# A change to a kernel

A Trainium2 kernel in raw Bass. Each change is traced through the code before it is run; then its result is given, and at the end why.

## The inputs

From the reference program:

~~~python
kernel_name = 'mk_adj_ffn_d1_adj_r2_e019e5'
_drawn_inputs = setup_inputs
def setup_inputs(seed: int=0):
    np.random.seed(seed)
    _w = jnp.asarray
    def _rec_inputs():
        import jax
        import jax.numpy as jnp
        _gk = jax.random.key(seed)
        x = -0.0005207 + 1.001 * jax.random.normal(jax.random.fold_in(_gk, 1), (8192, 128), jnp.float32)
        _a = jax.random.bernoulli(jax.random.fold_in(_gk, 2), 0.000488281, (8192, 8192))
        _a = jnp.logical_or(_a, jnp.swapaxes(_a, -1, -2))
        _a = jnp.logical_or(_a, jnp.eye(8192, dtype=bool))
        _af = _a.astype(jnp.float32)
        _af = _af * jax.random.uniform(jax.random.fold_in(_gk, 3), (8192, 8192), jnp.float32, 0.05, 1)
        adj = _af
        return (x, adj)
    x, adj = _rec_inputs()
    def _L0_gnn_setup():
        import jax, jax.numpy as jnp
        import numpy as np
        N = 4096
        F_IN = 128
        F_OUT = 128
        key = jax.random.key(seed)
        k1, k2, k3 = jax.random.split(key, 3)
        H = jax.random.normal(k1, (N, F_IN), dtype=jnp.float32)
        A_tilde = jax.random.uniform(k2, (N, N), dtype=jnp.float32)
        limit = np.sqrt(6.0 / (F_IN + F_OUT)).astype(np.float32)
        W = jax.random.uniform(k3, (F_IN, F_OUT), dtype=jnp.float32, minval=-limit, maxval=limit)
        return {'H': H, 'A_tilde': A_tilde, 'W': W}
    _L0_gnn_all = _L0_gnn_setup()
    _L0_gnn_in = {k: v for k, v in _L0_gnn_all.items() if k in ('W',)}
    del _L0_gnn_all
    def _L0_ffn_setup():
        import jax, jax.numpy as jnp
        import numpy as np
        B, K, D = (256, 16, 128)
        E = 32
        H = int(D * 0.25)
        key = jax.random.key(seed)
        ks = jax.random.split(key, 7)
        d_rs = D ** (-0.5)
        h_rs = H ** (-0.5)
        x = jax.random.normal(ks[0], (B, K, D), dtype=jnp.float32)
        router_w = jax.random.uniform(ks[1], (E, D), jnp.float32, -d_rs, d_rs)
        router_b = jax.random.uniform(ks[2], (E,), jnp.float32, -d_rs, d_rs)
        W1 = jax.random.uniform(ks[3], (E, D, H), jnp.float32, -h_rs, h_rs)
        b1 = jax.random.uniform(ks[4], (E, H), jnp.float32, -h_rs, h_rs)
        W2 = jax.random.uniform(ks[5], (E, H, D), jnp.float32, -d_rs, d_rs)
        b2 = jax.random.uniform(ks[6], (E, D), jnp.float32, -d_rs, d_rs)
        return {'x': x, 'router_w': router_w, 'router_b': router_b, 'W1': W1, 'b1': b1, 'W2': W2, 'b2': b2}
    _L0_ffn_all = _L0_ffn_setup()
    _L0_ffn_in = {k: v for k, v in _L0_ffn_all.items() if k in ('router_w', 'router_b', 'W1', 'b1', 'W2', 'b2')}
    del _L0_ffn_all
    return {'x': x, 'adj': adj, 'L0_gnn_W': _L0_gnn_in['W'], 'L0_ffn_router_w': _L0_ffn_in['router_w'], 'L0_ffn_router_b': _L0_ffn_in['router_b'], 'L0_ffn_W1': _L0_ffn_in['W1'], 'L0_ffn_b1': _L0_ffn_in['b1'], 'L0_ffn_W2': _L0_ffn_in['W2'], 'L0_ffn_b2': _L0_ffn_in['b2']}
def setup_inputs(seed=0):
    import zlib
    import numpy as np
    out = dict(_drawn_inputs(seed))
    spreads = {}
    factors = {'L0_ffn_b1': 4.286}
    for name, (base, spread) in spreads.items():
        noise = np.random.default_rng([zlib.crc32(name.encode()), seed]).standard_normal(out[name].shape)
        drawn = base * np.exp(spread * noise) if base else spread * noise
        out[name] = jnp.asarray(drawn.astype(out[name].dtype))
    for name, factor in factors.items():
        out[name] = (out[name] * factor).astype(out[name].dtype)
    return out
~~~

## The kernel

This version passes the check below.

~~~python
from contextlib import ExitStack
import concourse.bass as bass
from concourse import mybir
def gnn_ffn_kernel(nc, x, adj, gnn_w, router_w, router_b, w1, b1, w2, b2, out):
    F32, BF16 = mybir.dt.float32, mybir.dt.bfloat16
    ALU, ACT, AX = mybir.AluOpType, mybir.ActivationFunctionType, mybir.AxisListType
    N, D = x.shape
    E, _, HID = w1.shape
    P = 128
    SQ = 32
    A = B = P // SQ
    G = A * B
    ROWS = G * SQ
    STRIPS = N // ROWS
    TQ = 4
    QS = STRIPS // TQ
    HB = B // 2
    CW = HB * TQ * SQ
    KEEP = [4] * 4 + [3] * 7 + [2] * 5
    EC = P // HID
    SLICES = E // EC
    EPS = 1e-5
    BIG = 1e30
    RAW = 3
    SLOTS = 20
    SLOTS2 = 13
    BANKS1, BANKS2 = 5, 4
    ACT_GROUPS = 11
    LOOK = 10
    SLACK = 6
    LATE = 4
    def kept(s, t):
        return t <= s + KEEP[s]
    chunks1 = [(s, q, h) for s in range(STRIPS) for q in reversed(range(QS)) for h in range(2)]
    order2 = [s for s in reversed(range(STRIPS)) if not kept(s, STRIPS - 1)]
    chunks2 = [(s, q, h) for s in order2 for q in range(QS) if not kept(s, TQ * q + TQ - 1) for h in range(2)]
    chunks = chunks1 + chunks2
    def pieces_of(n):
        s, q, h = chunks[n]
        return [(s, t, h) for t in range(TQ * q, TQ * q + TQ) if kept(s, t) == (n < len(chunks1))]
    turned_order = [p for n in range(len(chunks)) for p in pieces_of(n)]
    landed = {p: i for i, p in enumerate(turned_order)}
    left = {s: [p for p in turned_order if p[0] == s and p[1] < s] for s in range(STRIPS)}
    column = {s: [(r, s, h) for r in range(s + 1) if kept(r, s) for h in range(2)] for s in range(STRIPS)}
    phase1 = [p for s in range(STRIPS) for p in left[s] + column[s]]
    phase2 = turned_order[len(phase1):]
    product = phase1 + phase2
    N1 = len(phase1)
    place = {p: i for i, p in enumerate(product)}
    def ends(part):
        found = {}
        for p in part:
            found[p[0]] = (found.get(p[0], (p,))[0], p)
        return found
    opens = {f for part in (phase1, phase2) for f, _ in ends(part).values()}
    done_1 = {s: place[l] + 1 for s, (_, l) in ends(phase1).items()}
    done_2 = {s: place[l] + 1 for s, (_, l) in ends(phase2).items()}
    closes = {l for part in (phase1, phase2) for _, l in ends(part).values()}
    before = {s: place[(left[s] + column[s])[max(0, len(left[s]) - LATE)]] for s in range(STRIPS)}
    slots = [("turned", k, len(product)) for k in range(SLOTS)]
    slots += [("g", s, before[s]) for s in range(0, STRIPS, 2)]
    slots += [("prod", s, done_1[s]) for s in range(0, STRIPS, 2)]
    slot_of, slot_free = {}, {}
    last = dict.fromkeys(slots, -1)
    reached = 0
    for i, p in enumerate(turned_order):
        while landed[product[reached]] < i:
            reached += 1
        free = [k for k in slots if place[p] < k[2] and (i < N1 or k[1] < SLOTS2)]
        k = min(free, key=lambda k: (0, k[2]) if last[k] < reached - SLACK else (1, last[k]))
        slot_of[p], slot_free[p] = k, last[k] + 1
        last[k] = place[p]
    saved_1 = {s: s + 1 for s in range(STRIPS)}
    saved_2 = {s: STRIPS + 1 + i for i, s in enumerate(order2)}
    save_at = {}
    for s in range(STRIPS):
        save_at.setdefault(max(t for t in range(STRIPS) if kept(s, t)) + 1, []).append(s)
    ffn = [s for s in range(STRIPS) if s not in order2] + order2
    start = [(len(phase2) - 1) * n // (STRIPS - 1) for n in range(STRIPS)]
    STEP = (0, 3, 5, 7, 9)
    for n, s in enumerate(ffn):
        assert s not in order2 or start[n] >= done_2[s] - 1 - N1
    steps_at = {}
    QUARTERS = 4
    for n in range(STRIPS):
        if 0 < n < STRIPS:
            steps_at.setdefault(start[n], []).append(("emit", n - 1))
        for k, d in enumerate(STEP[:4]):
            steps_at.setdefault(start[n] + d, []).append((("message", "flip", "route", "choose")[k], n))
        for c in range(QUARTERS):
            steps_at.setdefault(start[n] + STEP[4], []).append(("experts", n, c))
    end = len(phase2) - 1
    assert start[-1] == end and start[-2] + STEP[3] < end
    for i in [i for i in steps_at if i >= start[-2] + STEP[4]]:
        del steps_at[i]
    m, n = STRIPS - 2, STRIPS - 1
    steps_at[end] = [("message", n), ("experts", m, 0), ("experts", m, 1), ("flip", n), ("experts", m, 2),
                     ("route", n), ("experts", m, 3), ("choose", n), ("emit", m)]
    steps_at[end] += [("experts", n, c) for c in range(QUARTERS)] + [("emit", n)]
    steps_at[start[-2] + STEP[0]] = [("emit", m - 1), ("message", m)]
    TAIL = end + 1
    adj_v = adj.rearrange("(q g t r) c -> q t r g c", q=QS, g=G, t=TQ, r=SQ)
    x_v = x.rearrange("(q a b t r) f -> q t a r b f", q=QS, a=A, b=B, t=TQ, r=SQ)
    out_v = out.rearrange("(q a b t r) f -> q t a r b f", q=QS, a=A, b=B, t=TQ, r=SQ)
    ctx = ExitStack()
    with ctx:
        def sb(name, shape, dt=F32):
            return ctx.enter_context(nc.sbuf_tensor(name, shape, dt))
        def sem(name):
            return ctx.enter_context(nc.semaphore(name))
        raw = sb("raw", [P, RAW, G, CW])
        turned = sb("turned", [P, SLOTS, HB, ROWS])
        g = sb("g", [P, STRIPS, B, D])
        prod = sb("prod", [P, STRIPS, ROWS])
        rowscale = sb("rowscale", [P, STRIPS, B])
        root = sb("root", [P, B])
        part = sb("part", [P, 2, G, 2 * QS])
        part_q = sb("part_q", [P, G])
        ident = sb("ident", [P, P])
        quads = sb("quads", [P, A, SQ])
        eps = sb("eps", [P, 1])
        w_sb = sb("w_sb", [P, D])
        rw_nat = sb("rw_nat", [E, D])
        rw_t = sb("rw_t", [P, E])
        rb = sb("rb", [P, E])
        b1_nat = sb("b1_nat", [SLICES, P])
        b1_t = sb("b1_t", [P, SLICES])
        b2_sb = sb("b2_sb", [3 * E, D])
        b2_rest = sb("b2_rest", [3 * E, D])
        b2_part = sb("b2_part", [3 * E, 3, D], BF16)
        b2_sum = sb("b2_sum", [3 * E, D], BF16)
        off = sb("off", [E, E, HID], BF16)
        count = sb("count", [P, B, E])
        xs = sb("xs", [P, 2, B, D])
        stats = sb("stats", [P, B, 6])
        mv = sb("mv", [P, B, 2])
        rstd = sb("rstd", [P, 2, B])
        y_t1 = sb("y_t1", [P, B * P])
        best = sb("best", [P, B])
        first = sb("first", [P, B])
        def spare(k, at, size):
            return turned[:, SLOTS2 + k, :, :].rearrange("p b r -> p (b r)")[:, at:at + size]
        w1_sb = spare(0, 0, E * HID).rearrange("p (e h) -> p e h", e=E)
        w2_sb = spare(1, 0, SLICES * D).rearrange("p (c d) -> p c d", c=SLICES)
        hid = spare(2, 0, 2 * B * P).rearrange("p (k r) -> p k r", k=2)
        x1 = spare(3, 0, 2 * B * D).rearrange("p (k b d) -> p k b d", k=2, b=B)
        y_t = [y_t1[:, :], spare(4, 0, B * P)]
        y = spare(6, 0, B * D).rearrange("p (b d) -> p b d", b=B)
        hot_t = [spare(5, k * B * P // 2, B * P // 2).bitcast(BF16)[0:3 * E, :] for k in range(2)]
        logit, hit = (spare(4, B * P + k * B * E, B * E).rearrange("p (b e) -> p b e", b=B) for k in range(2))
        onehot = spare(5, B * P, 3 * B * E).rearrange("p (b k e) -> p b k e", b=B, k=3)
        def slot(p):
            kind, k, _ = slot_of[p]
            if kind == "turned":
                return turned[:, k, :, :]
            return prod[:, k:k + HB, :] if kind == "prod" else g[:, k:k + HB, :, :].rearrange("p k b d -> p k (b d)")
        banks = [ctx.enter_context(nc.psum_tensor(f"bank{i}", [P, 512], F32)) for i in range(8)]
        open_1, open_2 = banks[0:4] + banks[6:7], banks[0:4]
        pz = banks[4:6]
        po = banks[6]
        pm = banks[7]
        raw_in = [sem(f"raw_in{i}") for i in range(RAW)]
        raw_summed = sem("raw_summed")
        raw_by_act = sem("raw_by_act")
        piece_turned = sem("piece_turned")
        piece_used = sem("piece_used")
        prod_saved = sem("prod_saved")
        const_pool = sem("const_pool")
        const_dma = sem("const_dma")
        experts_in = sem("experts_in")
        const_turned = sem("const_turned")
        const_kept = sem("const_kept")
        x_in = [sem(f"x_in{i}") for i in range(2)]
        norm_var = sem("norm_var")
        norm_root = sem("norm_root")
        ln_ready = sem("ln_ready")
        ln_turned = sem("ln_turned")
        ln_t_kept = sem("ln_t_kept")
        xw_ready = sem("xw_ready")
        sums_part = sem("sums_part")
        sums_full = sem("sums_full")
        sums_root = sem("sums_root")
        g_ready = sem("g_ready")
        dve_chain = sem("dve_chain")
        b2_split = sem("b2_split")
        f_prod_turned = sem("f_prod_turned")
        f_msg = sem("f_msg")
        f_y = sem("f_y")
        f_y_turned = sem("f_y_turned")
        f_y_t = sem("f_y_t")
        f_logits = sem("f_logits")
        f_onehot = sem("f_onehot")
        f_hot_turned = sem("f_hot_turned")
        f_hot = sem("f_hot")
        f_z = sem("f_z")
        f_hid = sem("f_hid")
        f_o_part = sem("f_o_part")
        f_ffn_t = sem("f_ffn_t")
        f_out_turned = sem("f_out_turned")
        f_res = sem("f_res")
        stored = [sem(f"stored{i}") for i in range(2)]
        def as_read(bank):
            return bank[:, :].rearrange("p (a b r) -> p a b r", a=A, b=B)
        def by_share(v):
            return v.rearrange("p (b a r) -> p a b r", a=A, b=B)
        CONST_DMAS = 7
        CHUNK_IN = 16 * A
        block = ctx.enter_context(nc.Block())
        @block.sync
        def _(sp):
            for n, (s, q, h) in enumerate(chunks):
                if n >= RAW:
                    m = n - RAW
                    if pieces_of(m):
                        sp.wait_ge(piece_turned, landed[pieces_of(m)[-1]] + 1)
                    else:
                        sp.wait_ge(raw_summed, m + 1)
                    if m < len(chunks1):
                        sp.wait_ge(raw_by_act, ACT_GROUPS * (m + 1))
                for a in range(A):
                    col = (q * A + a) * 2 * CW + h * CW
                    sp.dma_start(raw[SQ * a:SQ * a + SQ, n % RAW, :, :],
                                 adj_v[s // TQ, s % TQ, :, :, col:col + CW]).then_inc(raw_in[n % RAW], 16)
        @block.gpsimd
        def _(pool):
            pool.memset(ident[:, :], 0.0).then_inc(const_pool, 1)
            pool.memset(quads[:, :, :], 0.0).then_inc(const_pool, 1)
            pool.memset(off[:, :, :], 0.0).then_inc(const_pool, 1)
            pool.memset(eps[:, :], EPS).then_inc(const_pool, 1)
            pool.wait_ge(const_pool, 4)
            pool.iota(count[:, :, :], pattern=[[0, B], [1, E]], base=-E, channel_multiplier=0,
                      allow_small_or_imprecise_dtypes=True).then_inc(const_pool, 1)
            pool.affine_select(out=ident[:, :], in_=ident[:, :], compare_op=ALU.not_equal, fill=1.0, base=0,
                               pattern=[[-1, P]], channel_multiplier=1).then_inc(const_pool, 1)
            pool.affine_select(out=off[:, :, :], in_=off[:, :, :], compare_op=ALU.is_equal, fill=-BIG, base=0,
                               pattern=[[1, E], [0, HID]], channel_multiplier=-1).then_inc(const_pool, 1)
            for a in range(A):
                pool.affine_select(out=quads[:, :, :], in_=quads[:, :, :], compare_op=ALU.not_equal, fill=1.0,
                                   base=-SQ * a, pattern=[[0, A], [-1, SQ]], channel_multiplier=1)\
                    .then_inc(const_pool, 1)
                pool.wait_ge(const_pool, 8 + a)
            def load_x(k, s):
                if 2 <= k < STRIPS + 2:
                    pool.wait_ge(ln_turned, k - 1)
                elif k >= 2:
                    pool.wait_ge(f_y, k - 1 - STRIPS)
                for a in range(A):
                    pool.dma_start(xs[SQ * a:SQ * a + SQ, k % 2, :, :], x_v[s // TQ, s % TQ, a])\
                        .then_inc(x_in[k % 2], 16)
            for s in range(STRIPS):
                load_x(s, s)
            load_x(STRIPS, ffn[0])
            pool.wait_ge(piece_used, N1)
            pool.dma_start(w1_sb, w1.rearrange("e d h -> d e h")).then_inc(experts_in, 16)
            pool.dma_start(w2_sb, w2.rearrange("(c e) h d -> (e h) c d", e=EC)).then_inc(experts_in, 16)
            for n in range(STRIPS):
                if n + 1 < STRIPS:
                    load_x(STRIPS + n + 1, ffn[n + 1])
                s = ffn[n]
                pool.wait_ge(f_res, n + 1)
                for a in range(A):
                    pool.dma_start(out_v[s // TQ, s % TQ, a], x1[SQ * a:SQ * a + SQ, n % 2, :, :])\
                        .then_inc(stored[n % 2], 16)
            for i in range(2):
                pool.wait_ge(stored[i], STRIPS // 2 * A * 16)
        @block.scalar
        def _(act):
            act.dma_start(w_sb[:, :], gnn_w).then_inc(const_dma, 16)
            act.dma_start(rw_nat[:, :], router_w).then_inc(const_dma, 16)
            act.dma_start(b1_nat[:, :], b1.rearrange("(c e) h -> c (e h)", e=EC)).then_inc(const_dma, 16)
            for k in range(3):
                act.dma_start(b2_sb[E * k:E * k + E, :], b2).then_inc(const_dma, 16)
            act.dma_start(rb[:, :], router_b.rearrange("(o e) -> o e", o=1).broadcast_to((P, E)))\
                .then_inc(const_dma, 16)
            act.wait_ge(const_turned, 1)
            nc.scalar.activation(rw_t[:, :], pm[:, 0:E], ACT.Copy)
            nc.scalar.activation(b1_t[:, :], pm[:, E:E + SLICES], ACT.Copy).then_inc(const_kept, 1)
            act.wait_ge(const_pool, 4)
            def norm_root_(k):
                act.wait_ge(norm_var, k + 1)
                if k >= 2:
                    act.wait_ge(ln_ready if k <= STRIPS else f_y,
                                k - 1 if k <= STRIPS else k - 1 - STRIPS)
                nc.scalar.activation(rstd[:, k % 2, :], mv[:, :, 1], ACT.Sqrt, bias=eps[:, 0:1])\
                    .then_inc(norm_root, 1)
            def turned_ln(s):
                act.wait_ge(ln_turned, s + 1)
                if s >= 1:
                    act.wait_ge(xw_ready, s)
                nc.scalar.activation(y_t[0], pz[0][:, :], ACT.Copy).then_inc(ln_t_kept, 1)
            def save(s):
                act.wait_ge(piece_used, done_1[s])
                nc.scalar.activation(by_share(prod[:, s, :]), as_read(open_1[s % BANKS1]), ACT.Copy).then_inc(prod_saved, 1)
            discard = [pm[:, i * CW:i * CW + CW] for i in range(2)]
            act.wait_ge(const_kept, 1)
            norm_root_(0)
            for n, (s, q, h) in enumerate(chunks1):
                act.wait_ge(raw_in[n % RAW], CHUNK_IN * (n // RAW + 1))
                if h == 0 and q == QS - 1 and s >= 2:
                    act.wait_ge(sums_part, s - 1)
                for i in range(ACT_GROUPS):
                    k = ACT_GROUPS * n + i
                    if k >= 2:
                        act.wait_ge(raw_by_act, k - 1)
                    nc.scalar.activation(discard[k % 2], raw[:, n % RAW, i, :], ACT.Copy,
                                         accum_out=part[:, s % 2, i, 2 * q + h:2 * q + h + 1])\
                        .then_inc(raw_by_act, 1)
                if h == 1 and q == QS - 1 and s + 1 < STRIPS:
                    norm_root_(s + 1)
                if h == 0 and q == 1:
                    turned_ln(s)
                    for r in save_at.get(s, []):
                        save(r)
                if h == 1 and q == 0:
                    act.wait_ge(sums_full, s + 1)
                    for a in range(A):
                        ins = nc.scalar.activation(root[SQ * a:SQ * a + SQ, :],
                                                   pz[0][SQ * a:SQ * a + SQ, B * a:B * a + B], ACT.Sqrt)
                    ins.then_inc(sums_root, 1)
            for r in save_at[STRIPS]:
                save(r)
            def message(n):
                s = ffn[n]
                act.wait_ge(f_prod_turned, n + 1)
                if n >= 2:
                    act.wait_ge(stored[n % 2], n // 2 * A * 16)
                for b in range(B):
                    ins = nc.scalar.activation(x1[:, n % 2, b, :], pm[:, b * D:b * D + D], ACT.Relu,
                                               scale=rowscale[:, s, b:b + 1])
                ins.then_inc(f_msg, 1)
                norm_root_(STRIPS + n)
            def flip(n):
                act.wait_ge(f_y_turned, n + 1)
                nc.scalar.activation(y_t[n % 2], pm[:, :], ACT.Copy).then_inc(f_y_t, 1)
            def choose(n):
                act.wait_ge(f_hot_turned, n + 1)
                nc.scalar.activation(hot_t[n % 2], pm[0:3 * E, :], ACT.Copy).then_inc(f_hot, 1)
            def experts(n, quarter):
                for c in range(2 * quarter, 2 * quarter + 2):
                    k = SLICES * n + c
                    act.wait_ge(f_z, k + 1)
                    if k >= 2:
                        act.wait_ge(f_o_part, k - 1)
                    nc.scalar.activation(hid[:, k % 2, :], pz[(c + 1) % 2][:, :], ACT.Relu, bias=b1_t[:, c:c + 1])\
                        .then_inc(f_hid, 1)
                if quarter == QUARTERS - 1:
                    act.wait_ge(f_o_part, SLICES * (n + 1))
                    nc.scalar.activation(prod[:, ffn[n], :], po[:, :], ACT.Relu).then_inc(f_ffn_t, 1)
            for i in range(TAIL):
                for what, *n in steps_at.get(i, []):
                    if what == "message":
                        message(*n)
                    elif what == "flip":
                        flip(*n)
                    elif what == "choose":
                        choose(*n)
                    elif what == "experts":
                        experts(*n)
        @block.vector
        def _(dve):
            links = [0]
            def chain(ins):
                links[0] += 1
                ins.then_inc(dve_chain, 1)
                dve.wait_ge(dve_chain, links[0])
            def layer_norm(k, src, dst, done):
                for b in range(B):
                    ins = nc.vector.bn_stats(stats[:, b, :], src[:, b, :])
                chain(ins)
                for b in range(B):
                    ins = nc.vector.bn_aggr(mv[:, b, :], stats[:, b, :])
                ins.then_inc(norm_var, 1)
                dve.wait_ge(norm_root, k + 1)
                chain(nc.vector.reciprocal(rstd[:, k % 2, :], rstd[:, k % 2, :]))
                for b in range(B):
                    ins = nc.vector.tensor_scalar(dst[:, b, :], src[:, b, :], mv[:, b, 0:1], rstd[:, k % 2, b:b + 1],
                                                  ALU.subtract, ALU.mult)
                ins.then_inc(done, 1)
            def norm_x(s):
                dve.wait_ge(x_in[s % 2], 64 * (s // 2 + 1))
                layer_norm(s, xs[:, s % 2, :, :], xs[:, s % 2, :, :], ln_ready)
            def turn(n):
                for p in pieces_of(n):
                    if slot_free[p] > 0:
                        dve.wait_ge(piece_used, slot_free[p])
                    src = raw[:, n % RAW, :, :].rearrange("p g (b t c) -> p g b t c", b=HB, t=TQ)
                    dst = slot(p).rearrange("p b (g r) -> p g b r", r=SQ)
                    nc.vector.transpose(dst, src[:, :, :, p[1] % TQ, :]).then_inc(piece_turned, 1)
            def finish_sums(s):
                dve.wait_ge(sums_root, s + 1)
                chain(nc.vector.reciprocal(rowscale[:, s, :], root[:, :]))
                dve.wait_ge(xw_ready, s + 1)
                nc.vector.tensor_tensor(g[:, s, :, :], pz[1][:, :].rearrange("p (b f) -> p b f", b=B),
                                        rowscale[:, s, :].unsqueeze(2).broadcast_to((P, B, D)),
                                        ALU.mult).then_inc(g_ready, 1)
            dve.wait_ge(const_dma, 16 * CONST_DMAS)
            chain(nc.vector.tensor_copy(b2_part[:, 0, :], b2_sb[:, :]))
            chain(nc.vector.tensor_tensor(b2_rest[:, :], b2_sb[:, :], b2_part[:, 0, :], ALU.subtract))
            chain(nc.vector.tensor_copy(b2_part[:, 1, :], b2_rest[:, :]))
            chain(nc.vector.tensor_tensor(b2_rest[:, :], b2_rest[:, :], b2_part[:, 1, :], ALU.subtract))
            chain(nc.vector.tensor_copy(b2_part[:, 2, :], b2_rest[:, :]))
            for k in range(3):
                ins = nc.vector.tensor_copy(b2_sum[E * k:E * k + E, :], b2_part[E * k:E * k + E, k, :])
            ins.then_inc(b2_split, 1)
            norm_x(0)
            for n, (s, q, h) in enumerate(chunks1):
                dve.wait_ge(raw_in[n % RAW], CHUNK_IN * (n // RAW + 1))
                nc.vector.tensor_reduce(part[:, s % 2, ACT_GROUPS:G, 2 * q + h], raw[:, n % RAW, ACT_GROUPS:G, :],
                                        AX.X, ALU.add).then_inc(raw_summed, 1)
                if h == 1 and q == 0:
                    dve.wait_ge(raw_summed, n + 1)
                    dve.wait_ge(raw_by_act, ACT_GROUPS * (n + 1))
                    if s >= 1:
                        dve.wait_ge(sums_full, s)
                    nc.vector.tensor_reduce(part_q[:, :], part[:, s % 2, :, :], AX.X, ALU.add)\
                        .then_inc(sums_part, 1)
                turn(n)
                if h == 1 and q == 0:
                    finish_sums(s)
                if h == 1 and q == QS - 1 and s + 1 < STRIPS:
                    norm_x(s + 1)
            def turn_chunk(n):
                dve.wait_ge(raw_in[n % RAW], CHUNK_IN * (n // RAW + 1))
                turn(n)
            def merge(s):
                dve.wait_ge(piece_used, done_2[s])
                dve.wait_ge(prod_saved, STRIPS)
                nc.vector.tensor_tensor(by_share(prod[:, s, :]), as_read(open_2[s % BANKS2]),
                                        by_share(prod[:, s, :]), ALU.add).then_inc(prod_saved, 1)
            def message(n):
                k = STRIPS + n
                dve.wait_ge(x_in[k % 2], 64 * (k // 2 + 1))
                dve.wait_ge(f_msg, n + 1)
                chain(nc.vector.tensor_tensor(x1[:, n % 2, :, :], xs[:, k % 2, :, :], x1[:, n % 2, :, :], ALU.add))
                if n >= 1:
                    dve.wait_ge(f_y_turned, n)
                layer_norm(k, x1[:, n % 2, :, :], y, f_y)
            def route(n):
                def wide(v):
                    return v.unsqueeze(2).broadcast_to((P, B, E))
                dve.wait_ge(f_logits, n + 1)
                chain(nc.vector.tensor_tensor(logit[:, :, :], pm[:, 0:B * E].rearrange("p (b e) -> p b e", b=B),
                                              rb[:, :].unsqueeze(1).broadcast_to((P, B, E)), ALU.add))
                chain(nc.vector.tensor_reduce(best[:, :], logit[:, :, :], AX.X, ALU.max))
                chain(nc.vector.tensor_tensor(hit[:, :, :], logit[:, :, :], wide(best[:, :]), ALU.is_equal))
                chain(nc.vector.tensor_tensor(hit[:, :, :], hit[:, :, :], count[:, :, :], ALU.mult))
                chain(nc.vector.tensor_reduce(first[:, :], hit[:, :, :], AX.X, ALU.min))
                if n >= 1:
                    dve.wait_ge(f_hot_turned, n)
                nc.vector.tensor_tensor(onehot, count[:, :, :].unsqueeze(2).broadcast_to((P, B, 3, E)),
                                        first[:, :].unsqueeze(2).unsqueeze(3).broadcast_to((P, B, 3, E)),
                                        ALU.is_equal)\
                    .then_inc(f_onehot, 1)
            def emit(n):
                dve.wait_ge(f_out_turned, n + 1)
                nc.vector.tensor_tensor(x1[:, n % 2, :, :], pz[0][:, :].rearrange("p (b f) -> p b f", b=B),
                                        x1[:, n % 2, :, :], ALU.add).then_inc(f_res, 1)
            todo = list(range(len(chunks1), len(chunks)))
            for i in range(TAIL):
                while todo and landed[pieces_of(todo[0])[-1]] - N1 < i + LOOK:
                    turn_chunk(todo.pop(0))
                if i < len(phase2) and phase2[i] in closes:
                    merge(phase2[i][0])
                for what, *n in steps_at.get(i, []):
                    if what == "message":
                        message(*n)
                    elif what == "route":
                        route(*n)
                    elif what == "emit":
                        emit(*n)
        @block.tensor
        def _(pe):
            pe.wait_ge(const_pool, 11)
            pe.wait_ge(const_dma, 16 * CONST_DMAS)
            nc.tensor.transpose(pm[:, 0:E], rw_nat[:, :], ident[0:E, 0:E])
            nc.tensor.transpose(pm[:, E:E + SLICES], b1_nat[:, :], ident[0:SLICES, 0:SLICES])\
                .then_inc(const_turned, 1)
            pe.wait_ge(const_kept, 1)
            def multiply(p):
                s, t, h = p
                pe.wait_ge(piece_turned, landed[p] + 1)
                if place[p] < N1:
                    bank = open_1[s % BANKS1]
                    if p in opens and s >= BANKS1:
                        pe.wait_ge(prod_saved, saved_1[s - BANKS1])
                else:
                    bank = open_2[s % BANKS2]
                    if p in opens:
                        earlier = [saved_2[r] for r in order2 if r % BANKS2 == s % BANKS2 and r > s]
                        pe.wait_ge(prod_saved, max(earlier, default=STRIPS))
                for b in range(HB):
                    ins = nc.tensor.matmul(bank[:, :], g[:, t, HB * h + b, :], slot(p)[:, b, :],
                                           start=(b == 0 and p in opens), stop=(b == HB - 1 and p in closes))
                ins.then_inc(piece_used, 1)
            def turn_ln(s):
                pe.wait_ge(ln_ready, s + 1)
                if s >= 1:
                    pe.wait_ge(sums_root, s)
                for b in range(B):
                    ins = nc.tensor.transpose(pz[0][:, b * P:b * P + P], xs[:, s % 2, b, :], ident[:, :])
                ins.then_inc(ln_turned, 1)
            def times_w(s):
                pe.wait_ge(ln_t_kept, s + 1)
                if s >= 1:
                    pe.wait_ge(g_ready, s)
                for b in range(B):
                    ins = nc.tensor.matmul(pz[1][:, b * D:b * D + D], y_t[0][:, b * P:b * P + P], w_sb[:, :],
                                           start=True, stop=True)
                ins.then_inc(xw_ready, 1)
            def sum_quads(s):
                pe.wait_ge(sums_part, s + 1)
                nc.tensor.matmul(pz[0][:, 0:G], quads[:, :, :], part_q[:, :], start=True, stop=True)\
                    .then_inc(sums_full, 1)
            turn_ln(0)
            for s in range(STRIPS):
                late = max(0, len(left[s]) - LATE)
                for p in left[s][:late]:
                    multiply(p)
                times_w(s)
                sum_quads(s)
                for p in left[s][late:]:
                    multiply(p)
                pe.wait_ge(g_ready, s + 1)
                for p in column[s]:
                    multiply(p)
                if s + 1 < STRIPS:
                    turn_ln(s + 1)
            def message(n):
                s = ffn[n]
                pe.wait_ge(prod_saved, saved_2.get(s, STRIPS))
                if n >= 1:
                    pe.wait_ge(f_hot, n)
                for b in range(B):
                    ins = nc.tensor.transpose(pm[:, b * D:b * D + D], prod[:, s, b * P:b * P + P], ident[:, :])
                ins.then_inc(f_prod_turned, 1)
            def flip(n):
                pe.wait_ge(f_y, n + 1)
                pe.wait_ge(f_msg, n + 1)
                for b in range(B):
                    ins = nc.tensor.transpose(pm[:, b * P:b * P + P], y[:, b, :], ident[:, :])
                ins.then_inc(f_y_turned, 1)
            def route(n):
                pe.wait_ge(f_y_t, n + 1)
                for b in range(B):
                    ins = nc.tensor.matmul(pm[:, b * E:b * E + E], y_t[n % 2][:, b * P:b * P + P], rw_t[:, :],
                                           start=True, stop=True)
                ins.then_inc(f_logits, 1)
            def choose(n):
                pe.wait_ge(f_onehot, n + 1)
                for b in range(B):
                    ins = nc.tensor.transpose(pm[0:3 * E, b * P:b * P + P], onehot[:, b, :, :], ident[:, :])
                ins.then_inc(f_hot_turned, 1)
            def experts(n, quarter):
                def hidden(c):
                    k = SLICES * n + c
                    if k == 0:
                        pe.wait_ge(experts_in, 32)
                    if c == 0:
                        pe.wait_ge(f_hot, n + 1)
                    if c == 1 and n >= 1:
                        pe.wait_ge(f_res, n)
                    if k >= 2:
                        pe.wait_ge(f_hid, k - 1)
                    bank = pz[(c + 1) % 2]
                    nc.tensor.matmul(bank[:, :], w1_sb[:, EC * c:EC * c + EC, :], y_t[n % 2],
                                     start=True, stop=False)
                    nc.tensor.matmul(bank[:, :], off[:, EC * c:EC * c + EC, :], hot_t[n % 2][0:E, :],
                                     start=False, stop=True).then_inc(f_z, 1)
                def output(c):
                    k = SLICES * n + c
                    if c == 0:
                        if n == 0:
                            pe.wait_ge(b2_split, 1)
                        else:
                            pe.wait_ge(f_ffn_t, n)
                        nc.tensor.matmul(po[:, :], b2_sum[:, :], hot_t[n % 2], start=True, stop=False)
                    pe.wait_ge(f_hid, k + 1)
                    nc.tensor.matmul(po[:, :], w2_sb[:, c, :], hid[:, k % 2, :], start=False,
                                     stop=(c == SLICES - 1)).then_inc(f_o_part, 1)
                for c in range(2 * quarter, 2 * quarter + 2):
                    hidden(c)
                    if c > 0:
                        output(c - 1)
                if quarter == QUARTERS - 1:
                    output(SLICES - 1)
            def emit(n):
                pe.wait_ge(f_ffn_t, n + 1)
                for b in range(B):
                    ins = nc.tensor.transpose(pz[0][:, b * P:b * P + P], prod[:, ffn[n], b * P:b * P + P], ident[:, :])
                ins.then_inc(f_out_turned, 1)
            for i in range(TAIL):
                if i < len(phase2):
                    multiply(phase2[i])
                for what, *n in steps_at.get(i, []):
                    {"message": message, "flip": flip, "route": route, "choose": choose,
                     "experts": experts, "emit": emit}[what](*n)
_INS = ["x", "adj", "L0_gnn_W", "L0_ffn_router_w", "L0_ffn_router_b", "L0_ffn_W1", "L0_ffn_b1", "L0_ffn_W2",
        "L0_ffn_b2"]
def kernel(**inputs):
    import numpy as np
    import concourse.bacc as bacc
    from concourse.bass_utils import run_bass_kernel_spmd
    nc = bacc.Bacc("TRN2", target_bir_lowering=False, num_devices=1)
    arrays, args = {}, []
    for name in _INS:
        a = np.ascontiguousarray(inputs[name])
        arrays[f"in_{name}"] = a
        args.append(nc.dram_tensor(f"in_{name}", a.shape, mybir.dt.from_np(a.dtype), kind="ExternalInput").ap())
    shape = arrays["in_x"].shape
    args.append(nc.dram_tensor("out_0", shape, mybir.dt.float32, kind="ExternalOutput").ap())
    gnn_ffn_kernel(nc, *args)
    r = run_bass_kernel_spmd(nc, [arrays], core_ids=[0])
    return r.results[0]["out_0"]
~~~

## The check

Each version is built for the chip and then run in the instruction-level simulator with its race detector on. The run must end, and the outputs must be finite and agree with the reference within bounds. A version can fail by a data race, a semaphore race, a deadlock, NaN or inf, wrong values, a read of memory that it has not written, or a refusal by the build. The simulator fills memory that was never written with NaN and refuses most reads of bytes that still belong to an earlier tile.

## Change 1, to the kernel above

~~~diff
--- before.py
+++ after.py
@@ -27,7 +27,7 @@
     BANKS1, BANKS2 = 5, 4
     ACT_GROUPS = 11
     LOOK = 10
-    SLACK = 6
+    SLACK = 5
     LATE = 4
     def kept(s, t):
         return t <= s + KEEP[s]
@@ -64,7 +64,7 @@
     last = dict.fromkeys(slots, -1)
     reached = 0
     for i, p in enumerate(turned_order):
-        while landed[product[reached]] < i:
+        while landed[product[reached]] < i and (i >= N1 or product[reached][1] < p[0]):
             reached += 1
         free = [k for k in slots if place[p] < k[2] and (i < N1 or k[1] < SLOTS2)]
         k = min(free, key=lambda k: (0, k[2]) if last[k] < reached - SLACK else (1, last[k]))
~~~

### Trace

1. The diff, hunk by hunk.
 - `SLACK = 6` becomes 5. It enters only `last[k] < reached - SLACK`, so it touches `slot_of` and `slot_free`: the regions of `turned`, `g` and `prod` given to transposed pieces, and DVE's `piece_used` wait values.
 - The `while` that advances `reached` gains `(i >= N1 or product[reached][1] < p[0])`. It touches the same tables, in phase 1 only.

2. Second hunk. While strip s is turned, `reached` may no longer enter `column[s]`, whose pieces have t = s. PE multiplies these only after `pe.wait_ge(g_ready, s + 1)`, and DVE gives g_ready(s) after the last `turn(n)` of the strip. `left[s]` has t < s and `column[s-1]` has t = s-1, so both still count. In strip 0 `reached` stays 0. In strip 1 it stops at 4. For s >= 4 the last turned piece (s,3,1) lies in `left[s]`, so nothing changes. The new term is only stricter, and it closes.

3. Does phase 1 still find slots? Live pieces at the end of strips 0 to 4 number 8, 14, 18, 20, 18. In strip 4, 20 live plus 12 turned make 32 before the last chunk. There are 20 turned slots, 8 prod, 5 g (6 to 14), and g(4) for places below 36. The pieces (4,0..3,0) can already be consumed when (4,0,1) needs a slot. For strips 1 to 3, `sum_quads` holds back at most two pieces that `reached` counts, fewer than the 5 of slack. No deadlock shows here.

4. Can a piece land on live g or prod data? The filter `place[p] < k[2]` is unchanged. g[s] is written after `xw_ready`, which follows every place below `before[s]`. prod[s] is written after `piece_used` reaches `done_1[s]`. This closes.

5. First hunk in phase 2. Product order equals turned order there, so `reached` = i. A slot is preferred when last <= i-6 (before: i-7). All 13 eligible slots share the deadline `len(product)`, so the lowest index outside the last five uses wins. After a few pieces this is a rotation over slots 0..5. Piece j (counted from N1) therefore waits for product j-6. Under SLACK 6 the rotation had seven slots and waited for j-7.

6. Can DVE stop on that wait while PE needs DVE? DVE at step i first runs `while todo and landed[...] - N1 < i + LOOK`, turning chunks that end at or before i+9, and only then runs its steps. The last such piece j = i+9 needs product i+3. PE at step i multiplies phase2[i], then runs its steps.

7. The numbers. Missing pieces per row 12..0 are 2,4,4,6,8,10,12,14,16,16,18,20,22, in total 152. `start[n]` = 151*n//15 = 0,10,20,...,140,151. Chunk ends from the front are 0,1,3,5,7,9,12,15,19,23,24,25,29,33. Row 7 keeps t <= 10, so its q=2 chunks hold the single piece t = 11 each, at indices 24 and 25.

8. Message to flip: DVE message is at start, PE flip at start+3. DVE at start may need product start+3, and PE multiplies it before `flip` at that step. This closes with nothing to spare.

9. Route to choose: DVE route is at start+5, PE choose at start+7 with `pe.wait_ge(f_onehot, n + 1)`. A chunk ending at start+14 would need product start+8, which is beyond choose. For n=0 no chunk ends at 14; the one ending at 15 is turned at step 6, after route(0) at step 5. For n=1, start is 10 and a chunk ends at 24.

10. Following n=1. At i=15, 24 < 25 holds, so DVE turns piece 24 before route(1). Its `slot_free` is N1+19, so it waits for product 18. PE finishes multiply 17 at step 17, then enters choose(1) and waits for f_onehot >= 2. Only DVE's route(1), behind the piece-24 wait, raises it. Product 18 is never issued. ACT's choose waits on f_hot_turned behind the same PE step, so it cannot help. Under SLACK 6 piece 24 waited for product 17, which precedes choose, so the passing code clears this place.

11. Correction check on step 5: do phase 1 leftovers spoil the rotation by j=24? After five phase-2 pieces the last five uses all lie in slots 0..5, and the one left over is always the choice. From j=11 at the latest its previous use is exactly j-6. The wait value stands.

12. Merge waits: start equals the row's merge index only for row 0 at 151, where no chunks remain. This closes.

13. Weighing. The `reached` guard is harmless. The smaller slack shortens the phase-2 rotation to six slots and creates a cycle DVE (piece 24) -> PE product 18 -> choose(1) -> DVE route(1). It holds on every schedule, since both queues issue in program order. No race or bad read comes before it. A deadlock in phase 2 is forecast.

Verdict before the run: it deadlocks (chance of passing: 4 in 100).

### Result

The version deadlocked.

~~~text
DeadlockException: Deadlock detected!
simulate(): machine quiescent with 31 timeline(s) still parked — deadlock:
  Core 0: PE waits for DVE, DVE waits for PE.
  Core 0: PE is stuck at I-8944 (Matmult, kernel.py:551): f_onehot (Sem133) is 1 and must be >= 2. DVE I-
~~~

## Trying a fix

Step 10 found this: PE, stuck in choose(1) with f_onehot 1 of 2, waits for DVE's route(1) behind piece 24's wait for product 18. A repair must bring LOOK + 8 - SLACK back to distance; LOOK = 9 does so for every row and keeps SLACK = 5.

~~~diff
--- before.py
+++ after.py
@@ -27,5 +27,5 @@
     BANKS1, BANKS2 = 5, 4
     ACT_GROUPS = 11
-    LOOK = 10
+    LOOK = 9
     SLACK = 5
     LATE = 4
~~~

DVE at step i now turns pieces up to i+8, and any phase-2 slot was last used by product j-6 or earlier, so it waits at most for product i+2. Route's start+5 then needs start+7, which PE multiplies before choose; message needs start+2, before flip. PE's piece i is still turned early, since chunks hold at most four pieces. The slot tables are unchanged, and phase 1 already ran through. A race hidden behind the deadlock is the remaining risk, and a small one. Chance of passing: 94 in 100.

The patched version passed the check.

The pass confirms that `LOOK = 9` cures the cycle with `SLACK = 5` and the guard kept; the patched version was not run on a chip. It gives up one piece of look-ahead in phase 2. A separate phase-2 slack in the slot key would also mend it. "LOOK + 8 - SLACK" is false: DVE at step i waits at most for product i + `LOOK` - 2 - `SLACK`, so i+2 again.

## Why change 1 failed

The rule comes from the code: each engine's stream is issued in program order, so a wait blocks everything behind it, and a turn admitted by `LOOK` must wait only for products that PE issues before it needs DVE's next step. Before the change the seventh slot in the rotation protected choose, with no product to spare. A chip would hang too, since the cycle lies in the streams and semaphores themselves.

The trace in hindsight. Step 10 decided it, with steps 5, 7 and 9 supplying its numbers, and the recount agrees with them.

Step 11 holds: at most five slots are excluded at any pick, phase 1 uses included, so every phase-2 pick lies in slots 0..5. Its "From j=11 at the latest" is a safe bound.

The patched version passed with the `reached` guard and `SLACK = 5` both in force in phase 1, where `LOOK` plays no part. That settles the doubt of step 3. No second fault showed.

To carry over. When a change alters how soon a slot is reused, recompute the product that each piece's slot waits for. Compare it with the last product PE issues before it waits on something DVE raises behind that piece, here with a look-ahead of `LOOK`.
